# A change to a kernel

A Trainium2 kernel in raw Bass. Each change is traced through the code before it is run; then its result is given, and at the end why.

## The inputs

The reference program's inputs, by name, type and shape:

~~~text
L0_attn_x: float32 [8, 256, 128]
L0_attn_W_in: float32 [256, 128]
L0_attn_W_conv: float32 [128, 1, 4]
L0_attn_b_conv: float32 [128]
L0_attn_W_xproj: float32 [32, 128]
L0_attn_W_dt: float32 [128, 128]
L0_attn_b_dt: float32 [128]
L0_attn_A_log: float32 [128, 16]
L0_attn_ln_gamma: float32 [128]
L0_attn_ln_beta: float32 [128]
L0_attn_W_out: float32 [128, 128]
L0_attn_b_out: float32 [128]
L0_ffn_gate_w: float32 [8, 128]
L0_ffn_gate_up_w: float32 [8, 1024, 128]
L0_ffn_down_w: float32 [8, 128, 512]
~~~

## The kernel

This version passes the check below. Parts that the changes do not touch are left out, as marked.

~~~python
from contextlib import ExitStack
import concourse.bass as bass
from concourse import mybir
ALU = mybir.AluOpType
ACT = mybir.ActivationFunctionType
AX = mybir.AxisListType
F32 = mybir.dt.float32
F32R = mybir.dt.float32r
BF16 = mybir.dt.bfloat16
I32 = mybir.dt.int32
I16 = mybir.dt.int16
U32 = mybir.dt.uint32
P = 128
B, L, D = 8, 256, 128
T = B * L
C = T // P
GROUPS, GC = 4, C // 4
GT = GC * P
E, F, TOPK = 8, 512, 2
FC = F // P
J = TOPK * C
NT = (T * TOPK - E) // P + E
RING = 6
UNROLL = 6
HEAD, TAIL = 6, 3
LOOPS = (NT - TAIL - HEAD) // UNROLL
TURN_AHEAD, DOWN_AFTER = 2, 2
X_SLOTS, W_SLOTS, H_SLOTS = 3, 3, 3
assert TURN_AHEAD == 2 and DOWN_AFTER == 2 and TURN_AHEAD < TAIL and DOWN_AFTER <= HEAD
PUT_AFTER = RING + TURN_AHEAD + DOWN_AFTER
LEAST_TILES = T * TOPK // P
PER_SLOT = tuple(len(range(r, NT, RING)) for r in range(RING))
HALVES = slice(0, F // 2), slice(F // 2, F)
GU = 2 * F
WCOLS = GU + FC * D
N = 16
TAPS = 4
PAD = TAPS
BLEN = L + PAD
EPS = 1e-5
BC_PARTS = 3
BCR = BC_PARTS * 2 * N
IN_BANK, DECAY_BANK = 2, 4
Z_BANK = 4, 5, 6, 7
DT_BANK, BC_BANK = 6, 7
Y_AFTER = 2
PE_BC_AT, ACT_HI_AT, DVE_LO_AT, PE_DT_AT = 2, 5, 7, 5
ACT_ABS_AT, ACT_RELU_AT, ACT_EXP_AT, ACT_LN_AT = 8, 9, 9, 11
POOL_CONSTANT_AT, POOL_DELTA_AT, POOL_GATE_AT = 6, 11, 12
ACT_BT_AT, PE_U_AT, ACT_U_AT = 10, 12, 15
Y_BANK = (0, 1, 0, 6)
ROUTER_BANK = 7
ROWS_FROM, ROWS_STEPS = 4, 8
TURN_BANK = 0
LOGITS_BANK = 2
CENTRED_BANK = 6
RAW_AT, HIT_AT, RANK_AT, OTHERS_AT = (7, 2 * C * E), (7, 3 * C * E), (6, 0), (6, C * E)
FAR = -3e38
START_BANK = 7
PIECES = (((0, 0, 2), (0, 2, 4), (1, 0, 4), (2, 0, 4), (3, 0, 4)),
          ((0, 0, 2), (0, 2, 4), (1, 0, 4), (2, 0, 4), (3, 0, 2), (3, 2, 4)))
X_BANK, GATE_BANK, UP_BANK, RESULT_BANK = (0, 7), (1, 3), (2, 6), (4, 5)
SETUP_BANK = 3, 1, 7
SPARE_BANK = 0
PREFIX_BANK = 1
B_LAG, TURN_LAG, ACT_LAG = 5, 4, 3
TURNED = 5, 7, 9, 11, 13, 15
PLAIN = tuple(n for n in range(N) if n not in TURNED)
B_BANK, PREP_BANK, S_BANK = 0, 1, 2
BC_ROWS = 2 * 2 * N
C_RING, C_STORE_AT = 8, 12
JQ = 2
K_IDENT, K_CENTRE, K_GATE = 0, P, 2 * P
K_FIRST = K_GATE + E
K_TRI = K_FIRST + 8
K_IOTA = K_TRI + P // 2
K_TILES = K_IOTA + P * JQ // 2
K_BLOCK = K_TILES + NT * JQ // 2
K_TILE = K_BLOCK + J // 2
K_P = K_TILE + NT
K_SEL = K_P + 1
K_ORDER = K_SEL + 2 * N
K_COLS = K_ORDER + E
V_BCONV, V_BDT, V_GAMMA, V_BETA, V_CONV = 0, 1, 2, 3, 4
V_ALOG = V_CONV + TAPS
V_COLS = V_ALOG + N
M_INX, M_INZ, M_DT, M_OUT, M_BOUT, M_BC = 0, D, 2 * D, 3 * D, 4 * D, 5 * D
M_COLS = M_BC + BCR
assert GU == 2 * FC * D
assert HEAD + LOOPS * UNROLL == NT - TAIL and UNROLL % RING == 0 and UNROLL % 6 == 0
def plain_before(q, n):
    return q * len(PLAIN) + sum(m < n for m in PLAIN)
def turned_before(q, n):
    return q * len(TURNED) + sum(m < n for m in TURNED)
def side(n):
    return n // 2 % 2
def halves_before(q, n):
    return q * (N // 2) + n // 2
def past(value):
    return not isinstance(value, int) or value > 0
def tile_steps(engine, step):
    for i in range(HEAD):
        step(i, i % UNROLL, lambda k: (i + k) // RING)
    with engine.Fori(0, LOOPS) as m:
        for u in range(UNROLL):
            step(m * UNROLL + (HEAD + u), (HEAD + u) % UNROLL,
                 lambda k: m * (UNROLL // RING) + (HEAD + u + k) // RING)
    for i in range(NT - TAIL, NT):
        step(i, i % UNROLL, lambda k: (i + k) // RING)
def lags_of_step(i):
    if isinstance(i, int) and i < DOWN_AFTER:
        return ()
    if isinstance(i, int) and i == NT - 2:
        return 2, 1
    if isinstance(i, int) and i == NT - 1:
        return 1,
    return DOWN_AFTER,
def within(t):
    return not isinstance(t, int) or t < NT
def macaron_block(nc, x_in, experts_in, consts_in, vectors_in, mats_in, out):
    with ExitStack() as ctx:
        def sb(name, shape, dt=F32):
            return ctx.enter_context(nc.sbuf_tensor(name, shape, dt))
        def sem(name):
            return ctx.enter_context(nc.semaphore(name))
        xn_dram = [nc.dram_tensor(f"xn_rows_{l}", (T, D), F32).ap() for l in range(2)]
        c_dram = nc.dram_tensor("c_rows", (GROUPS * N, GT), F32).ap()
        y_dram = [nc.dram_tensor(f"expert_rows_{l}", (TOPK * T, D), F32).ap() for l in range(2)]
        ps = ctx.enter_context(nc.psum_tensor("ps", [P, 8, 512], F32))
# ... lines 130 to 148 left out
        out_g = sb("out_g", [P, P])
        out_w = sb("out_w", [P, P])
        out_c = sb("out_c", [P, P])
        beta_b = sb("beta_b", [P, P])
        centred_gate = sb("centred_gate", [P, E])
        neg_a = sb("neg_a", [P, N])
        turned_out = sb("turned_out", [P, 2 * P])
        out_gate = sb("out_gate", [P, 2 * E])
        deviation = sb("deviation", [P, C])
        row_part = sb("row_part", [P, C, E])
        out_part = sb("out_part", [P, C, E])
        x = sb("x", [P, C, D])
        xn = sb("xn", [P, C, D])
# ... lines 162 to 164 left out
        var_e = sb("var_e", [P, C])
        rstd = sb("rstd", [P, C])
# ... lines 167 to 196 left out
        slot = sb("slot", [P, C, E])
# ... lines 198 to 201 left out
        JP = J // GROUPS
        PAIRS, PAIRS_G = J // JQ, JP // JQ
# ... lines 204 to 221 left out
        gelu, hact = hidden[:, 0:2], hidden[:, 2:2 + H_SLOTS]
        ysb = sb("ysb", [P, RING, D])
# ... lines 224 to 234 left out
                 + [shared[:, (6 + r) * GT:(7 + r) * GT] for r in range(2)])
        bc = sb("bc", [BC_ROWS, T], F32R)
        c_sb = sb("c_sb", [BCR, T])
        bt = sb("bt", [P, 2, GC, N])
        ut = sb("ut", [P, 2, GC, D])
        scaled = sb("scaled", [P, 2, GC, D])
        sb_decay = sb("sb_decay", [P, 2, GT])
        soft = hidden[:, 2, :]
        rings = ring_space[:, 0:6 * GT].rearrange("p (r t) -> p r t", r=6)
        out_scaled = shared[:, 0:4 * GT].rearrange("p (q t) -> p q t", q=GROUPS)
        bx, hs = [rings[:, 0], rings[:, 1], gelu[:, 0], gelu[:, 1]], rings[:, 2:6]
        consts_in_s, vectors_in_s, mats_in_s = sem("consts_loaded"), sem("vectors_loaded"), sem("mats_loaded")
        consts_rest_s = sem("consts_rest_loaded")
        x_loaded = [sem(f"x_loaded_{g}") for g in range(GROUPS)]
        w_loaded, down_loaded = sem("w_loaded"), sem("down_loaded")
        dve_order, act_order, pool_order = sem("dve_order"), sem("act_order"), sem("pool_order")
        consts_ready = sem("consts_ready")
        setup_mm, setup_copied = sem("setup_mm"), sem("setup_copied")
        xnT_padded = sem("xnT_padded")
        var_ready, rstd_ready, shift_ready = sem("var_ready"), sem("rstd_ready"), sem("shift_ready")
# ... lines 255 to 264 left out
        gathered = [sem(f"gathered_{r}") for r in range(RING)]
        scattered = [sem(f"scattered_{r}") for r in range(RING)]
        x_turned, xT_ready = sem("x_turned"), sem("xT_ready")
        w_gate_ready, w_up_ready = sem("w_gate_ready"), sem("w_up_ready")
        gate_done, gelu_done = sem("gate_done"), sem("gelu_done")
        up_done, hact_done = sem("up_done"), sem("hact_done")
        down_done, y_ready = sem("down_done"), sem("y_ready")
        y_loaded = [[sem(f"y_loaded_{l}_{i}") for i in range(len(PIECES[l]))] for l in range(2)]
        rows_known, lo_loaded, lo_added = sem("rows_known"), sem("lo_loaded"), sem("lo_added")
        rows_landed = sem("rows_landed")
        x_moved = sem("x_moved")
        conv_done, z_done, silu_done, gate_ready = sem("conv_done"), sem("z_done"), sem("silu_done"), sem("gate_ready")
        bc_made, dt_made, dt_read, exp_done, log_done = (
# ... lines 278 to 288 left out
        router_mm, router_copied = sem("router_mm"), sem("router_copied")
# ... lines 290 to 293 left out
        def spread(ap, axis, shape):
            return ap.unsqueeze(axis).to_broadcast(shape)
        def batch_pair(q):
            return xnT[:, 2 * q:2 * q + 2, PAD:BLEN]
# ... lines 298 to 305 left out
        def group_cols(q):
            return slice(q * GT, (q + 1) * GT) if isinstance(q, int) else bass.ds(q * GT, GT)
        def in_psum(bank, at):
            return ps[:, bank, at:at + C * E].rearrange("p (c e) -> p c e", e=E)
        def grp(g):
            return slice(g * GC, (g + 1) * GC)
        def wait_normalised(engine, s, g):
            engine.wait_ge(xn_ready, s * GROUPS + g + 1)
        def y_cols(q):
            return gate[:, group_cols(q)].rearrange("p (b t) -> p b t", b=2)
        block = ctx.enter_context(nc.Block())
        @block.sync
        def _(sp):
            def store_c(q):
                sp.wait_ge(c_copied, q + 1)
                sp.dma_start(c_dram[q * N:(q + 1) * N], c_sb[BCR - N:BCR, group_cols(q)]).then_inc(c_stored, 16)
            def c_rows():
                store_c(0)
                for q in range(GROUPS):
                    sp.wait_ge(c_stored, 16 * (q + 1))
                    for n in range(N):
                        k = q * N + n
                        if n == C_STORE_AT and q + 1 < GROUPS:
                            store_c(q + 1)
                        if k == C_RING - 2:
                            sp.wait_ge(gate_ready, GROUPS)
                        if k >= C_RING:
                            sp.wait_ge(hc_ready, k - C_RING + 1)
                        sp.dma_start(c_row[k % C_RING], c_dram[k:k + 1].to_broadcast([P, GT])
                                     ).then_inc(c_loaded[k % C_RING], 16)
            sp.dma_start(consts[:, 0:K_FIRST], consts_in[:, 0:K_FIRST]).then_inc(consts_in_s, 16)
            for g in range(GROUPS):
                sp.dma_start(x[:, grp(g), :], x_in[:, grp(g), :]).then_inc(x_loaded[g], 16)
            sp.dma_start(consts[:, K_FIRST:K_COLS], consts_in[:, K_FIRST:K_COLS]).then_inc(consts_rest_s, 16)
            for e in range(E):
                sp.dma_start(w_gate_up[:, e, :], experts_in[:, e, 0:GU]).then_inc(w_loaded, 16)
            for l in range(2):
                rows = xn_dram[l].rearrange("(p c) d -> p c d", p=P)
                y_rows = y_dram[l].rearrange("(p k c) d -> p k c d", k=TOPK, p=P)
                for g in range(GROUPS):
                    wait_normalised(sp, 2 * l, g)
                    sp.dma_start(rows[:, grp(g), :], xn[:, grp(g), :]).then_inc(xn_stored[g], 16)
                if l == 0:
                    sp.dma_start(w_down[:], experts_in[:, :, GU:WCOLS]).then_inc(down_loaded, 16)
                    sp.wait_ge(gathered[RING - 1], 16)
                    sp.dma_start(mats[:], mats_in).then_inc(mats_in_s, 16)
                    sp.dma_start(vectors[:], vectors_in).then_inc(vectors_in_s, 16)
                sp.wait_ge(rows_known, l + 1)
                def rows_of(k):
                    least = [len(range(r, LEAST_TILES, RING)) if k else 1 for r in range(RING)]
                    counts = [sp.value_load(row_count[0:1, k, r:r + 1], min_val=16 * (l * PER_SLOT[r] + least[r]),
                                            max_val=16 * (l + 1) * PER_SLOT[r]) for r in range(RING)]
                    for r in range(RING):
                        sp.wait_ge(scattered[r], counts[r])
                    sp.sem_inc(rows_landed, 1)
                    sp.wait_ge(rows_landed, TOPK * l + k + 1)
                rows_of(0)
                sp.dma_start(lo_rows, y_rows[:, 0]).then_inc(lo_loaded, 16)
                rows_of(1)
                for i, (g, a, b) in enumerate(PIECES[l]):
                    sp.dma_start(hi_rows[g][:, a:b], y_rows[:, 1, g * GC + a:g * GC + b]).then_inc(y_loaded[l][i], 16)
                if l == 0:
                    c_rows()
            for i, (g, a, b) in enumerate(PIECES[1]):
                sp.wait_ge(x_moved, len(PIECES[0]) + i + 1)
                sp.dma_start(out[:, g * GC + a:g * GC + b, :], x[:, g * GC + a:g * GC + b, :]).then_inc(stored, 16)
            for r in range(RING):
                sp.wait_ge(scattered[r], 16 * 2 * PER_SLOT[r])
            sp.wait_ge(stored, 16 * len(PIECES[1]))
        @block.gpsimd
        def _(pool):
# ... lines 377 to 390 left out
            def rsqrt(s, g, groups=1):
                v = slice(g * GC, (g + groups) * GC)
                pool.wait_ge(var_ready, s * GROUPS + g + groups)
                pool.tensor_tensor(rstd[:, v], var_e[:, v], neg_half[:, v], ALU.pow).then_inc(rstd_ready, groups)
# ... lines 395 to 408 left out
            def ffn(l):
                t0 = l * NT
                def get(t):
                    r = t % RING
                    if t >= RING:
                        pool.wait_ge(x_turned, t0 + t - RING + 1)
                    pool.indirect_dma_start(
                        out=xg[:, r, :], out_offset=None, in_=xn_dram[l],
                        in_offset=bass.IndirectOffsetOnAxis(ap=get_i[:, t:t + 1].bitcast(U32), axis=0),
                        bounds_check=T - 1, oob_is_err=False).then_inc(gathered[r], 16)
                def put(t):
                    pool.wait_ge(y_ready, t0 + t + 1)
                    pool.indirect_dma_start(
                        out=y_dram[l], in_=ysb[:, t % RING, :], in_offset=None,
                        out_offset=bass.IndirectOffsetOnAxis(ap=put_i[:, t:t + 1].bitcast(U32), axis=0),
                        bounds_check=TOPK * T - 1, oob_is_err=False).then_inc(scattered[t % RING], 16)
                for g in range(GROUPS):
                    pool.wait_ge(xn_stored[g], 16 * (l + 1))
                pool.wait_ge(index_ready, l + 1)
                for t in range(RING):
                    get(t)
                for t in range(RING, NT + PUT_AFTER):
                    if t < NT:
                        get(t)
                    if t >= PUT_AFTER:
                        put(t - PUT_AFTER)
            def mamba():
                rsqrt(1, 0)
                rsqrt(1, 1)
                rsqrt(1, 2)
                rsqrt(1, 3)
                pool.wait_ge(setup_copied, 3)
                pool.wait_ge(xn_ready, 2 * GROUPS)
                def add_constant(q):
                    rows = x[:, bass.ds(q * GC, GC), :]
                    pool.tensor_tensor(rows, rows, spread(out_c[:], 1, [P, GC, D]), ALU.add).then_inc(cb_added, 1)
                def add_delta(q):
                    pool.tensor_tensor(delta[:, group_cols(q)], delta[:, group_cols(q)], soft, ALU.add
                                       ).then_inc(delta_ready, 1)
                def gate_delta(q):
                    pool.tensor_tensor(gate[:, group_cols(q)], gate[:, group_cols(q)], delta[:, group_cols(q)], ALU.mult
                                       ).then_inc(dg_ready, 1)
                def prepare(q, n):
                    if n == POOL_CONSTANT_AT:
                        add_constant(q)
                    if n == POOL_DELTA_AT:
                        pool.wait_ge(log_done, q + 2)
                        add_delta(q + 1)
                    if n == POOL_GATE_AT:
                        pool.wait_ge(delta_ready, q + 2)
                        gate_delta(q + 1)
                def step(q, n, ring_new):
                    k = q * N + n
                    pool.wait_ge(h_ready, k + 1)
                    pool.wait_ge(c_loaded[n % C_RING], 16 * (q * (N // C_RING) + n // C_RING + 1))
                    if not ring_new:
                        pool.wait_ge(hc_summed, k - 3)
                    pool.tensor_tensor(hc[:, n % 4, :], hs[:, n % 4, :], c_row[n % C_RING],
                                       ALU.mult).then_inc(hc_ready, 1)
                for n in range(N):
                    step(0, n, n < 4)
                    prepare(0, n)
                with pool.Fori(1, GROUPS - 1) as q:
                    for n in range(N):
                        step(q, n, False)
                        prepare(q, n)
                for n in range(N):
                    step(GROUPS - 1, n, False)
                    if n == POOL_CONSTANT_AT:
                        add_constant(GROUPS - 1)
# ... lines 479 to 492 left out
        def _(act):
            def copy_turned(s, g):
                act.wait_ge(xn_turned, s * GROUPS + g + 1)
                nc.scalar.copy(batch_pair(g), ps[:, TURN_BANK + g % 2, :].rearrange("p (b t) -> p b t", b=2)
                               ).then_inc(xnT_ready, 1)
            order = [0]
            def normalise(s, g):
                act.wait_ge(shift_ready, (GROUPS if s else 0) + g + 1)
                if s:
                    act.wait_ge(xn_stored[g], 16)
                for c in range(g * GC, (g + 1) * GC):
                    i = nc.scalar.activation(xn[:, c, :], x[:, c, :], ACT.Identity, bias=shift[:, c:c + 1],
                                             scale=rstd[:, c:c + 1])
                i.then_inc(xn_ready, 1)
# ... lines 507 to 513 left out
            def load_table(function, i):
                nc.scalar.activation(table_use[:, i:i + 1], consts[:, 0:1], function)
# ... lines 516 to 518 left out
            def second_weight(l):
                act.wait_ge(ldiff_ready, l + 1)
                nc.scalar.activation(e2[:], ldiff[:], ACT.Exp).then_inc(e2_ready, 1)
            def ffn(l):
                t0 = l * NT
                def x_copy(t, slot):
                    act.wait_ge(x_turned, t0 + t + 1)
                    if past(t0 + t - X_SLOTS + 1):
                        act.wait_ge(up_done, t0 + t - X_SLOTS + 1)
                    nc.scalar.copy(xT[:, slot % X_SLOTS, :], ps[:, X_BANK[slot % 2], 0:P]).then_inc(xT_ready, 1)
                def read_expert(t, slot):
                    act.reg_load(act_expert[slot % UNROLL], weights_i[0:1, bass.ds(t, 1)])
                def gate_weights(t, slot):
                    at = act.snap(act_expert[slot % UNROLL], min_val=0, max_val=E - 1) * GU
                    if past(t0 + t - W_SLOTS + 1):
                        act.wait_ge(gate_done, t0 + t - W_SLOTS + 1)
                    act.wait_ge(w_loaded, 16 * E)
                    nc.scalar.copy(w_now[:, slot % W_SLOTS, 0:F], flat_gate_up[:, bass.ds(at, F)]).then_inc(w_gate_ready, 1)
                def act_gelu(t, slot):
                    act.wait_ge(gate_done, t0 + t + 1)
                    if past(t0 + t - 1):
                        act.wait_ge(hact_done, 2 * (t0 + t - 1))
                    for half in HALVES:
                        nc.scalar.activation(gelu[:, slot % 2, half], ps[:, GATE_BANK[slot % 2], half], ACT.Gelu
                                             ).then_inc(gelu_done, 1)
                def step(i, slot, rounds):
                    if within(i + TURN_AHEAD + 1):
                        read_expert(i + TURN_AHEAD + 1, slot + TURN_AHEAD + 1)
                    act_gelu(i, slot)
                    if within(i + TURN_AHEAD):
                        gate_weights(i + TURN_AHEAD, slot + TURN_AHEAD)
                        x_copy(i + TURN_AHEAD, slot + TURN_AHEAD)
                act.wait_ge(experts_ready, l + 1)
                for t in range(TURN_AHEAD + 1):
                    read_expert(t, t)
                for t in range(TURN_AHEAD):
                    gate_weights(t, t)
                x_copy(0, 0)
                load_table(ACT.Gelu, 2 + l)
                x_copy(1, 1)
                tile_steps(act, step)
            def mamba():
                def input_silu(q):
                    act.wait_ge(conv_done, q + 1)
                    if q >= 2:
                        act.wait_ge(gate_ready, q - 1)
                    nc.scalar.activation(silu[:, q % 2, :], ps[:, IN_BANK + q % 2, :], ACT.Silu,
                                         bias=vectors[:, V_BCONV:V_BCONV + 1]).then_inc(silu_done, 1)
                def bc_hi(q, bank):
                    nc.scalar.copy(bc[0:BC_ROWS, group_cols(q)], bank[0:BC_ROWS]).then_inc(bc_hi_done, 1)
                def copy_c(q, bank):
                    nc.scalar.copy(c_sb[BC_ROWS:BCR, group_cols(q)], bank[BC_ROWS:BCR]).then_inc(c_copied, 1)
                def copy_bt(q, bank):
                    act.wait_ge(bt_made, q + 1)
                    if q >= 2:
                        act.wait_ge(scaled_ready, (q - 1) * len(TURNED))
                    nc.scalar.copy(bt[:, q % 2].rearrange("p c n -> p (c n)"), bank[:, 0:GC * N]).then_inc(bt_copied, 1)
                def copy_u(q):
                    act.wait_ge(u_turned, q + 1)
                    if q >= 2:
                        act.wait_ge(scaled_ready, (q - 1) * len(TURNED))
                    nc.scalar.copy(ut[:, q % 2].rearrange("p c d -> p (c d)"), ps[:, PREP_BANK, :]).then_inc(u_copied, 1)
                def dt_abs(q, bank):
                    nc.scalar.activation(soft, bank, ACT.Abs, bias=vectors[:, V_BDT:V_BDT + 1])
# ... lines 583 to 610 left out
                def decay(q, n):
                    if past(q * N + n - 3):
                        act.wait_ge(h_ready, q * N + n - 3)
                    if n == 0:
                        act.wait_ge(delta_ready, q + 1)
                    from_delta = delta[:, bass.ds(q * GT, GT)].rearrange("p (b t) -> p b t", b=2)[:, :, 1:L]
                    to = sb_decay[:, side(n), :] if n % 2 else ps[:, DECAY_BANK + side(n), :]
                    nc.scalar.activation(to.rearrange("p (b t) -> p b t", b=2)[:, :, 1:L], from_delta, ACT.Exp,
                                         scale=neg_a[:, n:n + 1]).then_inc(sb_decay_ready if n % 2 else decay_ready, 1)
                def scale_u(q, n):
                    act.wait_ge(u_copied, q + 1)
                    act.wait_ge(bt_copied, q + 1)
                    if past(turned_before(q, n) - 1):
                        act.wait_ge(scaled_turned, turned_before(q, n) - 1)
                    for c in range(GC):
                        i = nc.scalar.activation(scaled[:, side(n), c, :], ut[:, q % 2, c, :], ACT.Copy, scale=bt[:, q % 2, c, n:n + 1])
                    i.then_inc(scaled_ready, 1)
                def make_ready(q, n):
                    if n in TURNED:
                        scale_u(q, n)
                    decay(q, n)
                act.wait_ge(setup_mm, 1)
                nc.scalar.copy(conv_w[:].rearrange("p a b -> p (a b)"), ps[:, SETUP_BANK[0], :]).then_inc(setup_copied, 1)
                act.wait_ge(setup_mm, 2)
                nc.scalar.copy(out_w[:], ps[:, SETUP_BANK[1], 0:P]).then_inc(setup_copied, 1)
                act.wait_ge(router_mm, 1)
                nc.scalar.copy(turned_out[:], ps[:, SETUP_BANK[0], 0:2 * P]).then_inc(router_copied, 1)
                act.wait_ge(router_mm, 2)
                nc.scalar.copy(out_gate[:], ps[:, SETUP_BANK[1], 0:2 * E]).then_inc(router_copied, 1)
                load_table(ACT.Silu, 0)
                copy_turned(1, 0)
                copy_turned(1, 1)
                input_silu(0)
                input_silu(1)
                copy_turned(1, 2)
                act.wait_ge(bc_made, 1)
                bc_hi(0, ps[:, BC_BANK, :])
# ... lines 648 to 688 left out
            act.wait_ge(vectors_in_s, 16)
            nc.scalar.activation(neg_a[:], vectors[:, V_ALOG:V_ALOG + N], ACT.Exp).then_inc(act_order, 1)
            order[0] += 1
            act.wait_ge(act_order, order[0])
            nc.scalar.mul(neg_a[:], neg_a[:], -1.0).then_inc(act_order, 1)
            order[0] += 1
            act.wait_ge(act_order, order[0])
            mamba()
            for g in range(GROUPS):
                scale_output(g)
            for g in range(GROUPS - 1):
                normalise(2, g)
            row_ids(1)
            normalise(2, GROUPS - 1)
            second_weight(1)
            ffn(1)
        @block.tensor
        def _(pe):
            def keep_clock(n, bank=SPARE_BANK):
                for _ in range(n):
                    pe.matmul(ps[:, bank, :], ones_b[:], spread(ones_b[:], 1, [P, F // P, P]), start=True, stop=True)
            def turn_group(s, g):
                if s == 0:
                    pe.wait_ge(x_loaded[g], 16)
                else:
                    wait_normalised(pe, s, g)
                if g >= 2:
                    pe.wait_ge(xnT_ready, s * GROUPS + g - 1)
                rows = xn if s == 1 else x
                for c in range(GC):
                    t = pe.transpose(ps[:, TURN_BANK + g % 2, c * P:(c + 1) * P], rows[:, g * GC + c, :], ident)
                t.then_inc(xn_turned, 1)
# ... lines 721 to 745 left out
                    for j in range(g * JP, (g + 1) * JP):
                        m = pe.matmul(ps[:, 4, 0:2 * NT], in_row[:, j // JQ, :, j % JQ],
                                      ids_rhs[:, :, j // JQ, :, j % JQ], start=(j == 0), stop=(j == J - 1))
                    m.then_inc(onehot_used, 1)
            def setup():
                pe.wait_ge(consts_ready, 1)
                for k in range(TAPS):
                    m = pe.transpose(ps[:, SETUP_BANK[0], k * P:(k + 1) * P], conv_rows[:, k, :], ident)
                m.then_inc(setup_mm, 1)
                pe.matmul(ps[:, SETUP_BANK[1], 0:P], consts[:, K_CENTRE:K_CENTRE + P], out_g[:],
                          start=True, stop=True).then_inc(setup_mm, 1)
                pe.matmul(ps[:, SETUP_BANK[2], 0:P], beta_b[:], mats[:, M_OUT:M_OUT + D],
                          start=True, stop=True).then_inc(setup_mm, 1)
            def ffn(l):
                t0 = l * NT
                def turn_x(t, slot, n):
                    r = slot % RING
                    pe.wait_ge(gathered[r], (l * PER_SLOT[r] + n + 1) * 16)
                    if past(t0 + t - 1):
                        pe.wait_ge(xT_ready, t0 + t - 1)
                    pe.transpose(ps[:, X_BANK[slot % 2], 0:P], xg[:, r, :], ident).then_inc(x_turned, 1)
                def through_w(bank, slot, first):
# ... lines 768 to 772 left out
                def gate(t, slot):
                    pe.wait_ge(xT_ready, t0 + t + 1)
                    pe.wait_ge(w_gate_ready, t0 + t + 1)
                    if past(t0 + t - 1):
# ... lines 777 to 783 left out
                def down(t, slot):
                    expert = weights_at(slot, FC * D)
                    if past(t0 + t - 1):
                        pe.wait_ge(y_ready, t0 + t - 1)
                    for f in range(FC):
                        if f % 2 == 0:
                            pe.wait_ge(hact_done, 2 * (t0 + t) + f // 2 + 1)
                        m = pe.matmul(ps[:, RESULT_BANK[slot % 2], 0:D], hact[:, slot % H_SLOTS, f * P:(f + 1) * P],
                                      flat_down[:, bass.ds(expert + f * D, D)], start=(f == 0), stop=(f == FC - 1))
                    m.then_inc(down_done, 1)
                def read_expert(t, slot):
                    pe.reg_load(weights_reg[slot % UNROLL], weights_i[0:1, bass.ds(t, 1)])
# ... lines 796 to 803 left out
                turn_x(0, 0, 0)
                def step(i, slot, rounds):
                    if within(i + 1):
                        read_expert(i + 1, slot + 1)
                    gate(i, slot)
                    if isinstance(i, int) and i == 0:
                        turn_x(1, 1, 0)
                    up(i, slot)
                    if within(i + TURN_AHEAD):
                        turn_x(i + TURN_AHEAD, slot + TURN_AHEAD, rounds(TURN_AHEAD))
                    if isinstance(i, int) and i == DOWN_AFTER:
                        pe.wait_ge(down_loaded, 16)
                    for lag in lags_of_step(i):
                        down(i - lag, slot - lag)
                tile_steps(pe, step)
                down(NT - 1, (NT - 1) % UNROLL)
            def mamba():
                def convolve(q):
                    if q >= 2:
                        pe.wait_ge(silu_done, q - 1)
                    pe.wait_ge(xnT_ready, GROUPS + q + 1)
                    for k in range(TAPS):
                        start = PAD - TAPS + 1 + k
                        m = pe.matmul(ps[:, IN_BANK + q % 2, :], conv_w[:, k, :],
                                      xnT[:, 2 * q:2 * q + 2, start:start + L], start=(k == 0), stop=(k == TAPS - 1))
                    m.then_inc(conv_done, 1)
                def through_w_z(q):
                    if q == 2:
                        pe.wait_ge(dt_read, 1)
                    if q == 3:
                        pe.wait_ge(bc_ready, 1)
                        pe.wait_ge(c_copied, 1)
                    pe.matmul(ps[:, Z_BANK[q], :], mats[:, M_INZ:M_INZ + D], batch_pair(q),
                              start=True, stop=True).then_inc(z_done, 1)
                def through_w_bc(q, bank):
                    pe.matmul(bank[0:BCR], mats[:, M_BC:M_BC + BCR], gate[:, group_cols(q)],
                              start=True, stop=True).then_inc(bc_made, 1)
                def through_w_dt(q, bank):
                    pe.matmul(bank, mats[:, M_DT:M_DT + D], gate[:, group_cols(q)],
                              start=True, stop=True).then_inc(dt_made, 1)
                setup()
                keep_clock(10)
                pe.wait_ge(setup_copied, 3)
                pe.transpose(ps[:, SETUP_BANK[0], 0:P], out_w[:], ident)
                pe.transpose(ps[:, SETUP_BANK[0], P:2 * P], out_c[:], ident).then_inc(router_mm, 1)
                pe.wait_ge(router_copied, 1)
                for i in range(2):
                    m = pe.matmul(ps[:, SETUP_BANK[1], i * E:(i + 1) * E], turned_out[:, i * P:(i + 1) * P], centred_gate[:],
                                  start=True, stop=True)
                m.then_inc(router_mm, 1)
                keep_clock(4)
                turn_group(1, 0)
                convolve(0)
                turn_group(1, 1)
                through_w_z(0)
                convolve(1)
                def turned_b(q, bank):
                    for c in range(GC):
                        m = pe.matmul(bank[:, c * N:(c + 1) * N], bc[0:BC_ROWS, q * GT + c * P:q * GT + (c + 1) * P],
                                      sel_r[0:BC_ROWS, 0:N], start=True, stop=True)
# ... lines 864 to 1026 left out
        def _(dve):
# ... lines 1028 to 1044 left out
            def normalise(s, g):
                dve.wait_ge(rstd_ready, s * GROUPS + g + 1)
                if s:
                    dve.wait_ge(xn_stored[g], 16)
                for c in range(g * GC, (g + 1) * GC):
                    i = dve.tensor_scalar(xn[:, c, :], x[:, c, :], mv[:, c, 0:1], rstd[:, c:c + 1],
                                          ALU.subtract, ALU.mult)
                i.then_inc(xn_ready, 1)
# ... lines 1053 to 1113 left out
            def second_weights(l):
                dve.wait_ge(e2_ready, l + 1)
                for i, relation in enumerate((ALU.is_lt, ALU.is_gt, ALU.is_lt)):
                    dve.tensor_tensor(in_order[:, i], slot_of[:, 0], slot_of[:, 1], relation)
                chain(dve.tensor_scalar(den[:], e2[:], 1.0, None, ALU.add))
                chain(dve.reciprocal(den[:], den[:]))
                dve.tensor_scalar(half_w[:, 0], den[:], 0.5, None, ALU.mult)
                chain(dve.tensor_tensor(half_w[:, 1], den[:], e2[:], ALU.mult))
                chain(dve.tensor_scalar(half_w[:, 1], half_w[:, 1], 0.5, None, ALU.mult))
                dve.tensor_tensor(straight[:], in_order[:, 0:TOPK], half_w[:], ALU.mult)
                chain(dve.tensor_tensor(crossed[:], in_order[:, 1:1 + TOPK], half_w[:], ALU.mult))
                dve.tensor_tensor(row_w[:, 0], straight[:, 0], straight[:, 1], ALU.add)
                dve.tensor_tensor(row_w[:, 1], crossed[:, 0], crossed[:, 1], ALU.add).then_inc(half_w_ready, 1)
            def count_tiles(l):
                for k, end in enumerate((base, tile_end)):
                    i = dve.tensor_scalar(below[:, k, 0:NT], consts[:, K_TILE:K_TILE + NT], end[:, E - 1:E], None, ALU.is_lt)
                chain(i)
                chain(dve.tensor_reduce(tiles_in[:], below[:].rearrange("p k (m r) -> p k r m", r=RING), AX.X, ALU.add))
                for r in range(RING):
                    i = dve.tensor_scalar(row_count[:, :, r], tiles_in[:, :, r], 16.0, 16.0 * l * PER_SLOT[r],
                                          ALU.mult, ALU.add)
                i.then_inc(rows_known, 1)
            def setup():
                dve.tensor_copy(sel_r[:], consts[:, K_SEL:K_SEL + 2 * N])
                dve.wait_ge(mats_in_s, 16)
                dve.wait_ge(vectors_in_s, 16)
                for k in range(TAPS):
                    dve.tensor_scalar(conv_rows[:, k, :], mats[:, M_INX:M_INX + D], vectors[:, V_CONV + k:V_CONV + k + 1],
                                      None, ALU.mult)
                dve.tensor_scalar(out_g[:], mats[:, M_OUT:M_OUT + D], vectors[:, V_GAMMA:V_GAMMA + 1], None, ALU.mult)
                dve.tensor_copy(beta_b[:], vectors[:, V_BETA:V_BETA + 1].to_broadcast([P, P])).then_inc(consts_ready, 1)
            def output_constant():
                dve.wait_ge(setup_mm, 3)
                dve.tensor_tensor(out_c[:], ps[:, SETUP_BANK[2], 0:P], mats[:, M_BOUT:M_BOUT + D], ALU.add
                                  ).then_inc(setup_copied, 1)
            def ffn(l):
                t0 = l * NT
                def read_expert(t, slot):
                    dve.reg_load(dve_expert[slot % UNROLL], weights_i[0:1, bass.ds(t, 1)])
                def up_weights(t, slot):
                    at = dve.snap(dve_expert[slot % UNROLL], min_val=0, max_val=E - 1) * GU
                    if past(t0 + t - W_SLOTS + 1):
                        dve.wait_ge(up_done, t0 + t - W_SLOTS + 1)
                    dve.wait_ge(w_loaded, 16 * E)
                    dve.tensor_copy(w_now[:, slot % W_SLOTS, F:GU], flat_gate_up[:, bass.ds(at + F, F)]).then_inc(w_up_ready, 1)
                def h_act(t, slot):
                    dve.wait_ge(up_done, t0 + t + 1)
                    if past(t0 + t - H_SLOTS + 1):
                        dve.wait_ge(down_done, t0 + t - H_SLOTS + 1)
                    for i, half in enumerate(HALVES):
                        dve.wait_ge(gelu_done, 2 * (t0 + t) + i + 1)
                        dve.tensor_tensor(hact[:, slot % H_SLOTS, half], ps[:, UP_BANK[slot % 2], half],
                                          gelu[:, slot % 2, half], ALU.mult).then_inc(hact_done, 1)
                def y_copy(t, slot, n):
                    r = slot % RING
                    dve.wait_ge(down_done, t0 + t + 1)
                    if past(l * PER_SLOT[r] + n):
                        dve.wait_ge(scattered[r], (l * PER_SLOT[r] + n) * 16)
                    dve.tensor_copy(ysb[:, r, :], ps[:, RESULT_BANK[slot % 2], 0:D]).then_inc(y_ready, 1)
                def step(i, slot, rounds):
                    if within(i + TURN_AHEAD + 1):
                        read_expert(i + TURN_AHEAD + 1, slot + TURN_AHEAD + 1)
                    h_act(i, slot)
                    for lag in lags_of_step(i):
                        y_copy(i - lag, slot - lag, rounds(-lag))
                    if within(i + TURN_AHEAD):
                        up_weights(i + TURN_AHEAD, slot + TURN_AHEAD)
                    if l == 0 and isinstance(i, int) and i == NT - TAIL:
                        setup()
                dve.wait_ge(experts_ready, l + 1)
                for t in range(TURN_AHEAD + 1):
                    read_expert(t, t)
                for t in range(TURN_AHEAD):
                    up_weights(t, t)
                count_tiles(l)
                second_weights(l)
                tile_steps(dve, step)
                y_copy(NT - 1, (NT - 1) % UNROLL, (NT - 1) // RING)
            def add_lo(l, i):
                g, a, b = PIECES[l][i]
                dve.wait_ge(half_w_ready, l + 1)
                dve.wait_ge(lo_loaded, 16 * (l + 1))
                for c in range(g * GC + a, g * GC + b):
                    m = dve.scalar_tensor_tensor(out=x[:, c, :], in0=lo_rows[:, c, :], scalar=row_w[:, 0, c:c + 1],
                                                 in1=x[:, c, :], op0=ALU.mult, op1=ALU.add)
                m.then_inc(lo_added, 1)
            def add_hi(l, i):
                g, a, b = PIECES[l][i]
                dve.wait_ge(lo_added, l * len(PIECES[0]) + i + 1)
                dve.wait_ge(y_loaded[l][i], 16)
                for c in range(a, b):
                    at = g * GC + c
                    m = dve.scalar_tensor_tensor(out=x[:, at, :], in0=hi_rows[g][:, c, :], scalar=row_w[:, 1, at:at + 1],
                                                 in1=x[:, at, :], op0=ALU.mult, op1=ALU.add)
                m.then_inc(x_moved, 1)
            def moved_statistics(i):
                dve.wait_ge(x_moved, i + 1)
                input_statistics(PIECES[0][i][0])
            def mamba():
                def gate_product(q):
                    dve.wait_ge(silu_done, q + 1)
                    dve.wait_ge(z_done, q + 1)
                    dve.tensor_tensor(gate[:, q * GT:(q + 1) * GT], ps[:, Z_BANK[q], :], silu[:, q % 2, :],
                                      ALU.mult).then_inc(gate_ready, 1)
                def bc_lo(q, bank):
                    dve.wait_ge(bc_hi_done, q + 1)
                    part = bc[0:2 * N, group_cols(q)]
                    dve.tensor_tensor(part, bank[0:2 * N], part.bitcast(F32), ALU.subtract).then_inc(bc_ready, 1)
                add_lo(0, 0)
                add_lo(0, 1)
                add_hi(0, 0)
                add_hi(0, 1)
                output_constant()
                moved_statistics(1)
                add_lo(0, 2)
                normalise(1, 0)
                add_hi(0, 2)
                add_lo(0, 3)
                moved_statistics(2)
                add_hi(0, 3)
                normalise(1, 1)
                add_lo(0, 4)
                moved_statistics(3)
                add_hi(0, 4)
                normalise(1, 2)
                dve.wait_ge(x_moved, len(PIECES[0]))
                gate_product(0)
                input_statistics(PIECES[0][4][0])
# ... lines 1242 to 1249 left out
                dve.wait_ge(delta_ready, 1)
                dve.tensor_tensor(gate[:, 0:GT], gate[:, 0:GT], delta[:, 0:GT], ALU.mult).then_inc(dg_ready, 1)
                def y_add(q, bank=None):
                    dve.wait_ge(hc_summed, (q + 1) * N)
# ... lines 1254 to 1350 left out
            dve.wait_ge(xnT_padded, 1)
            route(0)
            ffn(0)
            mamba()
            route(1)
            ffn(1)
            add_lo(1, 0)
            for i in range(len(PIECES[1])):
                if i + 1 < len(PIECES[1]):
                    add_lo(1, i + 1)
                add_hi(1, i)
_INS = ["x_rows", "experts", "consts", "vectors", "mats"]
def _constants(gate_w):
    import numpy as np
    k = np.zeros((P, K_COLS), np.float32)
    i = np.arange(P)
    def halved(rows):
        bits = np.ascontiguousarray(np.broadcast_to(rows, (P, rows.shape[-1])), np.float32).view(np.uint32) >> 16
        return bits.astype(np.uint16).view(np.float32)
    k[:, K_TRI:K_IOTA] = halved((i[:, None] < i[None, :]).astype(np.float32))
    k[:, K_IOTA:K_TILES] = halved(np.repeat(np.arange(P), JQ))
    k[:, K_TILES:K_BLOCK] = halved(np.repeat(P * np.arange(NT), JQ))
    k[:, K_BLOCK:K_TILE] = halved(np.arange(J))
    k[:, K_CENTRE:K_CENTRE + P] = np.eye(P) - 1.0 / P
    k[:, K_IDENT:K_IDENT + P] = np.eye(P)
    k[:, K_TILE:K_TILE + NT] = P * np.arange(NT)
    k[:, K_P] = i - P
    k[:, K_ORDER:K_ORDER + E] = np.arange(E) - E
    k[:, K_GATE:K_GATE + E] = gate_w.T
    k[0:2 * 2 * N, K_SEL:K_SEL + 2 * N] = (i[0:2 * 2 * N, None] % (2 * N)) == np.arange(2 * N)
    return k
def kernel(**inputs):
# ... lines 1383 to 1400 left out
    args = [nc.dram_tensor(f"in_{k}", arrays[k].shape, mybir.dt.from_np(arrays[k].dtype), kind="ExternalInput").ap()
            for k in _INS]
    args.append(nc.dram_tensor("out_rows", (P, C, D), F32, kind="ExternalOutput").ap())
# ... lines 1404 to 1407 left out
~~~

## The check

Each version is built for the chip and then run in the instruction-level simulator with its race detector on. The run must end, and the outputs must be finite and agree with the reference within bounds. A version can fail by a data race, a semaphore race, a deadlock, NaN or inf, wrong values, a read of memory that it has not written, or a refusal by the build. The simulator fills memory that was never written with NaN and refuses most reads of bytes that still belong to an earlier tile.

## Change 1, to the kernel above

~~~diff
--- before.py
+++ after.py
@@ -28,6 +28,8 @@
 X_SLOTS, W_SLOTS, H_SLOTS = 3, 3, 3
 assert TURN_AHEAD == 2 and DOWN_AFTER == 2 and TURN_AHEAD < TAIL and DOWN_AFTER <= HEAD
 PUT_AFTER = RING + TURN_AHEAD + DOWN_AFTER
+GIVEN = 2
+GIVEN_H, GIVEN_Y = NT - GIVEN, NT - GIVEN - DOWN_AFTER
 LEAST_TILES = T * TOPK // P
 PER_SLOT = tuple(len(range(r, NT, RING)) for r in range(RING))
 HALVES = slice(0, F // 2), slice(F // 2, F)
@@ -87,6 +89,7 @@
 M_INX, M_INZ, M_DT, M_OUT, M_BOUT, M_BC = 0, D, 2 * D, 3 * D, 4 * D, 5 * D
 M_COLS = M_BC + BCR
 assert GU == 2 * FC * D
+assert GIVEN < TAIL and DOWN_AFTER == 2 and HEAD > 0
 assert HEAD + LOOPS * UNROLL == NT - TAIL and UNROLL % RING == 0 and UNROLL % 6 == 0
 def plain_before(q, n):
     return q * len(PLAIN) + sum(m < n for m in PLAIN)
@@ -115,6 +118,8 @@
     if isinstance(i, int) and i == NT - 1:
         return 1,
     return DOWN_AFTER,
+def given(i, start):
+    return isinstance(i, int) and i >= start
 def within(t):
     return not isinstance(t, int) or t < NT
 def macaron_block(nc, x_in, experts_in, consts_in, vectors_in, mats_in, out):
@@ -152,6 +157,7 @@
         beta_b = sb("beta_b", [P, P])
         centred_gate = sb("centred_gate", [P, E])
         neg_a = sb("neg_a", [P, N])
+        log_var = sb("log_var", [P, GC])
         turned_out = sb("turned_out", [P, 2 * P])
         out_gate = sb("out_gate", [P, 2 * E])
         deviation = sb("deviation", [P, C])
@@ -238,6 +244,7 @@
         bt = sb("bt", [P, 2, GC, N])
         ut = sb("ut", [P, 2, GC, D])
         scaled = sb("scaled", [P, 2, GC, D])
+        up_rows = scaled[:].rearrange("p s c d -> p s (c d)")
         sb_decay = sb("sb_decay", [P, 2, GT])
         soft = hidden[:, 2, :]
         rings = ring_space[:, 0:6 * GT].rearrange("p (r t) -> p r t", r=6)
@@ -268,6 +275,7 @@
         w_gate_ready, w_up_ready = sem("w_gate_ready"), sem("w_up_ready")
         gate_done, gelu_done = sem("gate_done"), sem("gelu_done")
         up_done, hact_done = sem("up_done"), sem("hact_done")
+        up_copied = sem("up_copied")
         down_done, y_ready = sem("down_done"), sem("y_ready")
         y_loaded = [[sem(f"y_loaded_{l}_{i}") for i in range(len(PIECES[l]))] for l in range(2)]
         rows_known, lo_loaded, lo_added = sem("rows_known"), sem("lo_loaded"), sem("lo_added")
@@ -422,6 +430,15 @@
                         out=y_dram[l], in_=ysb[:, t % RING, :], in_offset=None,
                         out_offset=bass.IndirectOffsetOnAxis(ap=put_i[:, t:t + 1].bitcast(U32), axis=0),
                         bounds_check=TOPK * T - 1, oob_is_err=False).then_inc(scattered[t % RING], 16)
+                def h_act(t):
+                    slot = t % UNROLL
+                    pool.wait_ge(up_copied, l * GIVEN + t - GIVEN_H + 1)
+                    pool.wait_ge(hact_done, 2 * (t0 + t))
+                    pool.wait_ge(down_done, t0 + t - H_SLOTS + 1)
+                    for i, half in enumerate(HALVES):
+                        pool.wait_ge(gelu_done, 2 * (t0 + t) + i + 1)
+                        pool.tensor_tensor(hact[:, slot % H_SLOTS, half], up_rows[:, (t - GIVEN_H) % 2, half],
+                                           gelu[:, slot % 2, half], ALU.mult).then_inc(hact_done, 1)
                 for g in range(GROUPS):
                     pool.wait_ge(xn_stored[g], 16 * (l + 1))
                 pool.wait_ge(index_ready, l + 1)
@@ -432,8 +449,11 @@
                         get(t)
                     if t >= PUT_AFTER:
                         put(t - PUT_AFTER)
+                    if t - PUT_AFTER == GIVEN_Y - 1:
+                        h_act(GIVEN_H)
+                    if t - PUT_AFTER == GIVEN_Y + 1:
+                        h_act(GIVEN_H + 1)
             def mamba():
-                rsqrt(1, 0)
                 rsqrt(1, 1)
                 rsqrt(1, 2)
                 rsqrt(1, 3)
@@ -541,10 +561,24 @@
                     for half in HALVES:
                         nc.scalar.activation(gelu[:, slot % 2, half], ps[:, GATE_BANK[slot % 2], half], ACT.Gelu
                                              ).then_inc(gelu_done, 1)
+                def up_copy(t, slot):
+                    act.wait_ge(up_done, t0 + t + 1)
+                    nc.scalar.copy(up_rows[:, t - GIVEN_H, :], ps[:, UP_BANK[slot % 2], :]).then_inc(up_copied, 1)
+                def y_copy(t, slot):
+                    r = slot % RING
+                    act.wait_ge(down_done, t0 + t + 1)
+                    act.wait_ge(y_ready, t0 + t)
+                    act.wait_ge(scattered[r], (l * PER_SLOT[r] + t // RING) * 16)
+                    nc.scalar.copy(ysb[:, r, :], ps[:, RESULT_BANK[slot % 2], 0:D]).then_inc(y_ready, 1)
                 def step(i, slot, rounds):
                     if within(i + TURN_AHEAD + 1):
                         read_expert(i + TURN_AHEAD + 1, slot + TURN_AHEAD + 1)
                     act_gelu(i, slot)
+                    if given(i, GIVEN_H):
+                        up_copy(i, slot)
+                    for lag in lags_of_step(i):
+                        if given(i, GIVEN_Y + lag):
+                            y_copy(i - lag, slot - lag)
                     if within(i + TURN_AHEAD):
                         gate_weights(i + TURN_AHEAD, slot + TURN_AHEAD)
                         x_copy(i + TURN_AHEAD, slot + TURN_AHEAD)
@@ -557,6 +591,12 @@
                 load_table(ACT.Gelu, 2 + l)
                 x_copy(1, 1)
                 tile_steps(act, step)
+            def last_copy(l):
+                r = (NT - 1) % RING
+                act.wait_ge(down_done, (l + 1) * NT)
+                act.wait_ge(y_ready, (l + 1) * NT - 1)
+                act.wait_ge(scattered[r], ((l + 1) * PER_SLOT[r] - 1) * 16)
+                nc.scalar.copy(ysb[:, r, :], ps[:, RESULT_BANK[(NT - 1) % UNROLL % 2], 0:D]).then_inc(y_ready, 1)
             def mamba():
                 def input_silu(q):
                     act.wait_ge(conv_done, q + 1)
@@ -629,16 +669,24 @@
                     if n in TURNED:
                         scale_u(q, n)
                     decay(q, n)
+                def root(g):
+                    act.wait_ge(var_ready, GROUPS + g + 1)
+                    nc.scalar.activation(log_var[:], var_e[:, grp(g)], ACT.Ln).then_inc(act_order, 1)
+                    order[0] += 1
+                    act.wait_ge(act_order, order[0])
+                    nc.scalar.activation(rstd[:, grp(g)], log_var[:], ACT.Exp, scale=-0.5).then_inc(rstd_ready, 1)
                 act.wait_ge(setup_mm, 1)
                 nc.scalar.copy(conv_w[:].rearrange("p a b -> p (a b)"), ps[:, SETUP_BANK[0], :]).then_inc(setup_copied, 1)
                 act.wait_ge(setup_mm, 2)
                 nc.scalar.copy(out_w[:], ps[:, SETUP_BANK[1], 0:P]).then_inc(setup_copied, 1)
+                last_copy(0)
+                root(0)
                 act.wait_ge(router_mm, 1)
                 nc.scalar.copy(turned_out[:], ps[:, SETUP_BANK[0], 0:2 * P]).then_inc(router_copied, 1)
+                load_table(ACT.Silu, 0)
+                copy_turned(1, 0)
                 act.wait_ge(router_mm, 2)
                 nc.scalar.copy(out_gate[:], ps[:, SETUP_BANK[1], 0:2 * E]).then_inc(router_copied, 1)
-                load_table(ACT.Silu, 0)
-                copy_turned(1, 0)
                 copy_turned(1, 1)
                 input_silu(0)
                 input_silu(1)
@@ -702,6 +750,7 @@
             normalise(2, GROUPS - 1)
             second_weight(1)
             ffn(1)
+            last_copy(1)
         @block.tensor
         def _(pe):
             def keep_clock(n, bank=SPARE_BANK):
@@ -749,6 +798,8 @@
                     m.then_inc(onehot_used, 1)
             def setup():
                 pe.wait_ge(consts_ready, 1)
+                pe.wait_ge(gelu_done, 2 * NT)
+                pe.wait_ge(xT_ready, NT)
                 for k in range(TAPS):
                     m = pe.transpose(ps[:, SETUP_BANK[0], k * P:(k + 1) * P], conv_rows[:, k, :], ident)
                 m.then_inc(setup_mm, 1)
@@ -816,6 +867,8 @@
                     for lag in lags_of_step(i):
                         down(i - lag, slot - lag)
                 tile_steps(pe, step)
+                if l == 0:
+                    setup()
                 down(NT - 1, (NT - 1) % UNROLL)
             def mamba():
                 def convolve(q):
@@ -841,19 +894,18 @@
                 def through_w_dt(q, bank):
                     pe.matmul(bank, mats[:, M_DT:M_DT + D], gate[:, group_cols(q)],
                               start=True, stop=True).then_inc(dt_made, 1)
-                setup()
-                keep_clock(10)
                 pe.wait_ge(setup_copied, 3)
                 pe.transpose(ps[:, SETUP_BANK[0], 0:P], out_w[:], ident)
                 pe.transpose(ps[:, SETUP_BANK[0], P:2 * P], out_c[:], ident).then_inc(router_mm, 1)
+                keep_clock(4)
+                turn_group(1, 0)
                 pe.wait_ge(router_copied, 1)
                 for i in range(2):
                     m = pe.matmul(ps[:, SETUP_BANK[1], i * E:(i + 1) * E], turned_out[:, i * P:(i + 1) * P], centred_gate[:],
                                   start=True, stop=True)
                 m.then_inc(router_mm, 1)
-                keep_clock(4)
-                turn_group(1, 0)
                 convolve(0)
+                pe.wait_ge(router_copied, 2)
                 turn_group(1, 1)
                 through_w_z(0)
                 convolve(1)
@@ -1173,12 +1225,14 @@
                 def step(i, slot, rounds):
                     if within(i + TURN_AHEAD + 1):
                         read_expert(i + TURN_AHEAD + 1, slot + TURN_AHEAD + 1)
-                    h_act(i, slot)
+                    if not given(i, GIVEN_H):
+                        h_act(i, slot)
                     for lag in lags_of_step(i):
-                        y_copy(i - lag, slot - lag, rounds(-lag))
+                        if not given(i, GIVEN_Y + lag):
+                            y_copy(i - lag, slot - lag, rounds(-lag))
                     if within(i + TURN_AHEAD):
                         up_weights(i + TURN_AHEAD, slot + TURN_AHEAD)
-                    if l == 0 and isinstance(i, int) and i == NT - TAIL:
+                    if l == 0 and isinstance(i, int) and i == HEAD - 1:
                         setup()
                 dve.wait_ge(experts_ready, l + 1)
                 for t in range(TURN_AHEAD + 1):
@@ -1188,7 +1242,6 @@
                 count_tiles(l)
                 second_weights(l)
                 tile_steps(dve, step)
-                y_copy(NT - 1, (NT - 1) % UNROLL, (NT - 1) // RING)
             def add_lo(l, i):
                 g, a, b = PIECES[l][i]
                 dve.wait_ge(half_w_ready, l + 1)
@@ -1219,20 +1272,17 @@
                     dve.wait_ge(bc_hi_done, q + 1)
                     part = bc[0:2 * N, group_cols(q)]
                     dve.tensor_tensor(part, bank[0:2 * N], part.bitcast(F32), ALU.subtract).then_inc(bc_ready, 1)
-                add_lo(0, 0)
-                add_lo(0, 1)
+                for i in range(len(PIECES[0])):
+                    add_lo(0, i)
                 add_hi(0, 0)
                 add_hi(0, 1)
+                moved_statistics(1)
                 output_constant()
-                moved_statistics(1)
-                add_lo(0, 2)
                 normalise(1, 0)
                 add_hi(0, 2)
-                add_lo(0, 3)
                 moved_statistics(2)
                 add_hi(0, 3)
                 normalise(1, 1)
-                add_lo(0, 4)
                 moved_statistics(3)
                 add_hi(0, 4)
                 normalise(1, 2)
@@ -1354,10 +1404,9 @@
             mamba()
             route(1)
             ffn(1)
-            add_lo(1, 0)
             for i in range(len(PIECES[1])):
-                if i + 1 < len(PIECES[1]):
-                    add_lo(1, i + 1)
+                add_lo(1, i)
+            for i in range(len(PIECES[1])):
                 add_hi(1, i)
 _INS = ["x_rows", "experts", "consts", "vectors", "mats"]
 def _constants(gate_w):
~~~

### Trace

1. Hunks in order.
- Constants: GIVEN = 2, GIVEN_H = 37, GIVEN_Y = 35 (NT = 39); an assert; `given`.
- SBUF: new `log_var` [P, 4]; `up_rows`, a view of `scaled`. New semaphore `up_copied`.
- Pool: `h_act` for tiles 37 and 38 (hact, gelu, up_rows; hact_done); `rsqrt(1, 0)` goes.
- ACT: `up_copy` (UP_BANK 6, 2), `y_copy` and `last_copy` (RESULT_BANK, ysb, y_ready), `root(0)` (var_e, log_var, rstd; act_order, rstd_ready). The out_gate copy moves behind `copy_turned(1, 0)`.
- PE: `setup()` moves before the last `down`, with two waits; `keep_clock(10)` goes; `turn_group(1, 0)` moves up; a router_copied wait is added.
- DVE: the last h_act and y_copy calls go; `setup()` moves from step 36 to step 5; all add_lo precede add_hi; output_constant follows moved_statistics(1).

2. Which tiles change hands? Loop trips pass a non-int `i`, so `given` is False there. Step 36: lag 2, `given(36, 37)` is False, so DVE copies y34. Step 37: lags 2 and 1, thresholds 37 and 36, so ACT copies y35 and y36. Step 38: lag 1, ACT copies y37. `last_copy` takes y38. DVE multiplies h up to 36, Pool 37 and 38. Each tile has exactly one owner, in both layers.

3. y_ready has two incrementers. DVE y34 brings it to 35; ACT y35 waits `y_ready, t0 + t` = 35, so no increment overlaps. The scattered waits are t//6 rounds: t=35, slot 5, 80 (put 29 last); 36, slot 0, 96 (put 30); 37, slot 1, 96; 38, slot 2, (7-1)*16 = 96 (put 32). The next put on each slot needs the copy itself, so no later DMA can fill the count. Layer 1 adds 7*16, or 6*16 for slot 5. Result banks are 5, 4, 5, 4; down(37) waits y_ready 36 and down(38) 37, which cover the ACT reads.

4. hact_done also has two. Pool tile 37 waits 74, after both DVE halves of tile 36, and down_done 35, which frees hact slot 1 (tile 34). Tile 38 waits 76 and down_done 36 (slot 2, tile 35). Both wait their gelu halves and up_copied 1 and 2 (3 and 4 in layer 1). Gelu slots 1 and 0 match ACT's writes. The operands are all SBUF, so the rule of the Trainium skill's PSUM page that GpSimd cannot touch PSUM is respected: ACT carries the PSUM half out first.

5. Can Pool's place in the put sequence deadlock? t runs to 48. After put(34) comes h_act(37), needing up(37) and gelu(37): PE runs gate(37) and up(37) before down(35), and ACT runs gelu and up_copy before y35. Then put(35) and put(36) need y_ready 36 and 37, from ACT step 37, which needs down(36), and that needs DVE's h36. Then h_act(38) needs ACT step 38's up_copy, which precedes the wait for down(37). down(37) needs Pool's h37, already issued. down(38) needs h38. No cycle.

6. Who else owns the bytes of `up_rows`? `scaled` is its own tensor, defined after every left-out allocation. Layer 0: scale_u on ACT follows last_copy's wait for down_done 39, and down(38) waited hact_done 78, after both Pool reads. Layer 1: PE's transposes out of `scaled` precede PE's up(37), whose up_done ACT waits for. Pool's late gelu reads also precede any mamba write to bx: DVE passes rstd_ready 5, raised by root behind last_copy.

7. UP banks: tile 38 uses bank 2, last read by DVE h36; tile 37 uses bank 6. Convolve(0) rewrites bank 2 after xnT_ready 5, an ACT increment behind up_copy(38) on a queue the Trainium skill's PSUM page calls strict FIFO. The lines of `up` that hold its hact wait are partly left out.

8. PE setup writes banks 3, 1, 7 before down(38). Gate tiles 37 and 38 sit in 3 and 1; `gelu_done, 2 * NT` covers both reads. Bank 7 held x of tile 37; `xT_ready, NT` covers it, and bank 0 for the later keep_clock(4). ACT reaches gelu(38) from gate(38), already issued, so the wait ends. down(38) writes bank 4, apart from these.

9. DVE setup at step 5 waits mats_in_s and vectors_in_s. SP issues them after gathered[5] reaches 16, from Pool's first six gets, and before its rows_known wait; no dependence on a later DVE step. PE reads conv_rows, out_g, beta_b behind consts_ready. out_g and beta_b are own tensors. Does conv_rows or sel_r share bytes with a buffer that tiles 6 to 36 use? Their allocations are left out; this stays open and is the main residual risk.

10. root(0): `var_ready, GROUPS + g + 1` = 5, raised by moved_statistics(1). Ln to Exp on log_var has the act_order wait, with order[0] advanced by the one increment. The Exp writes rstd[:, 0:4] = var_e^-0.5, the pow's value up to table error; assuming var_e includes EPS as the pow used it. Can Pool's rsqrt(1, 1) supply rstd_ready 5 instead? It waits var_ready 6, from moved_statistics(2), which DVE issues after normalise(1, 0) has passed its wait on 5. Closed. Left-out ACT lines using act_order are not judged.

11. Mamba start, order by engine. ACT: conv_w, out_w, last_copy, root, turned_out (router_mm 1), copy_turned(1, 0), out_gate (router_mm 2), copy_turned(1, 1). PE: down(38), setup_copied 3, transposes into bank 3, turn_group(1, 0) (xn_ready 5), router_copied 1, gate matmuls into bank 1, convolve(0), router_copied 2, turn_group(1, 1) into bank 1. DVE: add_lo, add_hi, statistics, output_constant (setup_mm 3), normalise(1, 0). ACT's root needs only DVE statistics, which need y rows; put(38) needs last_copy, which is before root. No cycle. Bank 1 is reused only after out_gate is read; convolve(1)'s bank 3 is free from router_copied 1; z bank 4 is written after ACT read it in last_copy.

12. add_lo moved ahead: add_hi(i) still waits lo_added l*5+i+1 and x_moved order is unchanged, so stores in layer 1 see both additions. lo_rows arrives in one DMA behind lo_loaded. The `half_w_ready` wait stays.

13. Weighing: no fault found. The riskiest new access is Pool's read of up_rows and gelu with its write to hact, closed by up_copied, `hact_done, 2 * (t0 + t)` and the gelu_done waits; the next is PE's early setup in banks 1, 3, 7, closed by gelu_done 78 and xT_ready 39. The open point is the left-out place of conv_rows and sel_r. The forecast is a pass.

Verdict before the run: it passes the check (chance of passing: 80 in 100).

### Result

The version passed the check. It also gave the right result on a Trainium2 chip.

## Why change 1 passed

A near version failed with a data race:

~~~text
PsumBankConflict: PSUM bank conflict (core 0): PE WRITE(ps) and the earlier Activation READ(ps) both use PSUM bank 1, partitions 0-31, and nothing orders them: the earlier instruction is Activation instruction #183 and engine PE is only synchronized with Activation instructions through #180.
Prior Instruction I-1881 : ACT Activation out=[dt.float32@hidden_set+256:[[2560, 128], [1, 256]]] in=[dt.float32@ps_set+768:[[4096, 128], [1, 256]], 0, 1, 0] func=ActivationFunctionType.Gelu  update:S[gelu_done]++1
[cut]
~~~

From that version to this one:

~~~diff
--- before.py
+++ after.py
@@ -799,4 +799,6 @@
             def setup():
                 pe.wait_ge(consts_ready, 1)
+                pe.wait_ge(gelu_done, 2 * NT)
+                pe.wait_ge(xT_ready, NT)
                 for k in range(TAPS):
                     m = pe.transpose(ps[:, SETUP_BANK[0], k * P:(k + 1) * P], conv_rows[:, k, :], ident)
~~~

PE `setup()` now runs before `down(NT - 1, ...)`, and its first matmul after the transposes writes bank 1 through `SETUP_BANK[1]`. Tile 38 has slot 2, so its gate values are also in bank 1, where ACT's Gelu reads them. Before the change, `setup()` stood after the last `down`. That `down` waits up to hact_done 78, and DVE's products followed both Gelu halves, so the read had ended.

The new line `pe.wait_ge(gelu_done, 2 * NT)` (78) replaces that order. Layer 0 raises gelu_done twice per tile, so 78 includes tile 38's second half.

The near version lacks the two added waits. Its message names a PE write and a Gelu read in bank 1 with input `ps_set+768`, which is 512 + 256, the second half of bank 1. The output `hidden_set+256` is the second half of gelu slot 0. This is tile 38; the writer is likely the `SETUP_BANK[1]` matmul. "only synchronized ... through #180" fits `down(37)`'s wait for y_ready 36: counting back from #183, #180 is likely ACT's y35 copy.

The deciding rule comes from the message, and the Trainium skill's PSUM page agrees: two engines may not touch one bank and quadrant unordered. The wait `xT_ready, NT` repeats what `gate(38)` already waited for; a version with only one of the waits was not run.

The trace in hindsight. The forecast was right. Step 8 decided it: it placed tiles 37 and 38 in banks 3 and 1 and closed both reads with gelu_done 78, exactly the order whose absence the near version shows. Step 13 ranked Pool's `h_act` as the riskiest access and this early setup second; the run shows that the second was a real risk. The open doubt of step 9, where conv_rows and sel_r lie, is settled for this simulator run and for the reported chip result. Steps 6 and 10 leaned partly on left-out lines (the PE transposes out of `scaled`, the writes to `bx`, the statistics behind var_ready), and step 7 said so of `up`.

To carry over. When PE work that writes reused PSUM banks is moved ahead of the last matmul whose wait chain covered another engine's reads, recount the last tiles' banks and check that a wait before the moved write includes the last read of each.
